# A change to a kernel

A Trainium2 kernel in Tile for eight cores. Each change is traced through the code before it is run; then its result is given, and at the end why.

## The inputs

From the reference program:

~~~python
kernel_name = 'mk_adaln_d1_jaxref_r8_395dfc'
_drawn_inputs = setup_float32
def setup_float32(seed: int=0):
    np.random.seed(seed)
    _w = jnp.asarray
    def _L0_attn_setup():
        import jax, jax.numpy as jnp
        import numpy as np
        HEADS = 16
        KV_HEADS = 4
        DIM_HEAD = 64
        SCALE = DIM_HEAD ** (-0.5)
        def _rotate_half(x):
            x1, x2 = jnp.split(x, 2, axis=-1)
            return jnp.concatenate((-x2, x1), axis=-1)
        def _rope_freqs(n, d):
            inv_freq = 1.0 / 10000.0 ** (jnp.arange(0, d, 2, dtype=jnp.float32) / d)
            freqs = jnp.einsum('i,j->ij', jnp.arange(n, dtype=jnp.float32), inv_freq)
            return jnp.concatenate((freqs, freqs), axis=-1)
        key = jax.random.key(0)
        ks = jax.random.split(key, 4)
        b, n, dim = (2, 256, 128)
        inner = HEADS * DIM_HEAD
        s = dim ** (-0.5)
        return {'x': jax.random.normal(ks[0], (b, n, dim), jnp.float32), 'Wq': jax.random.normal(ks[1], (dim, inner), jnp.float32) * s, 'Wkv': jax.random.normal(ks[2], (dim, DIM_HEAD * KV_HEADS * 2), jnp.float32) * s, 'Wo': jax.random.normal(ks[3], (inner, dim), jnp.float32) * s, 'bo': jnp.zeros((dim,), jnp.float32)}
    _L0_attn_in = _L0_attn_setup()
    def _L0_ffn_setup():
        import jax, jax.numpy as jnp
        import numpy as np
        def _binarize(w):
            alpha = jax.lax.stop_gradient(jnp.mean(jnp.abs(w), axis=1, keepdims=True))
            bw = alpha * jnp.sign(w)
            return w + jax.lax.stop_gradient(bw - w)
        key = jax.random.key(0)
        k1, k2, k3, k4, k5 = jax.random.split(key, 5)
        D, H = (128, 512)
        x = jax.random.normal(k1, (64, 196, D), dtype=jnp.float32)
        w1 = jax.random.normal(k2, (H, D), dtype=jnp.float32) * 0.02
        b1 = jax.random.normal(k3, (H,), dtype=jnp.float32) * 0.02
        w2 = jax.random.normal(k4, (D, H), dtype=jnp.float32) * 0.02
        b2 = jax.random.normal(k5, (D,), dtype=jnp.float32) * 0.02
        return {'x': x, 'w1': w1, 'b1': b1, 'w2': w2, 'b2': b2}
    _L0_ffn_in = _L0_ffn_setup()
    _L0_c = _w((lambda *s: np.random.randn(*s).astype(np.float32) * 0.05)(16, 128))
    _L0_wmod = _w((lambda *s: np.random.randn(*s).astype(np.float32) * 0.05)(128, 6 * 128) * 128 ** (-0.5))
    _d = {'L0_attn_x': _L0_attn_in['x'], 'L0_attn_Wq': _L0_attn_in['Wq'], 'L0_attn_Wkv': _L0_attn_in['Wkv'], 'L0_attn_Wo': _L0_attn_in['Wo'], 'L0_attn_bo': _L0_attn_in['bo'], 'L0_ffn_w1': _L0_ffn_in['w1'], 'L0_ffn_b1': _L0_ffn_in['b1'], 'L0_ffn_w2': _L0_ffn_in['w2'], 'L0_ffn_b2': _L0_ffn_in['b2'], 'L0_c': _L0_c, 'L0_wmod': _L0_wmod}
    _x0 = _d['L0_attn_x']
    _d['L0_attn_x'] = jax.random.normal(jax.random.fold_in(jax.random.key(0), 1), (16, 256, 128), dtype=_x0.dtype)
    del _x0
    return _d
def setup_float32(seed=0):
    import zlib
    import numpy as np
    out = dict(_drawn_inputs(seed))
    spreads = {'L0_attn_bo': (0.0, 0.325)}
    factors = {'L0_ffn_w1': 6.708, 'L0_ffn_b1': 8.0, 'L0_ffn_w2': 6.502, 'L0_ffn_b2': 8.0}
    for name, (base, spread) in spreads.items():
        noise = np.random.default_rng([zlib.crc32(name.encode()), seed]).standard_normal(out[name].shape)
        drawn = base * np.exp(spread * noise) if base else spread * noise
        out[name] = jnp.asarray(drawn.astype(out[name].dtype))
    for name, factor in factors.items():
        out[name] = (out[name] * factor).astype(out[name].dtype)
    return out
def setup_inputs():
    return {k: jnp.asarray(v).astype(jnp.bfloat16) for k, v in setup_float32(0).items()}
~~~

## The kernel

This version passes the check below.

~~~python
import numpy as np
import ml_dtypes
import concourse.bass as bass
import concourse.tile as tile
from concourse import mybir
from concourse.libnrt import (
    PhysicalAddress,
    get_dma_mask_from_physical,
    logical_to_physical_core_id,
)
AF = mybir.ActivationFunctionType
OP = mybir.AluOpType
BF = mybir.dt.bfloat16
F32 = mybir.dt.float32
AX = mybir.AxisListType
EPS = 1e-5
LO, HI = 1e-20, 1e20
ET = mybir.EngineType
ORDER = """
stat0:V mex:A msl:V mm:P fl0:P rs0:A xn0:V mcp:V gate:G dga:G cb1:G tx0:P fl2:P fl3:P ht0:V q0.1:P ra0.1:A
stat1:V rs1:A sg2:A q0.0:P r0.0:V fl1:P u0_0:P ur0_0:V u0_1:P ur0_1:V u0_23:P ur0_23:V gap:P gabc:A q1.1:P
ra1.1:A q1.0:P r1.0:V q2.1:P r2.1:V sg1:A kp0_23:P xn1:G tx1:P ht1:V q2.0:P r2.0:V kc0_23:A s2.1.1:P e2.1.1:A
q3.1:P r3.1:V rg0.1:G q3.0:P ra3.0:A rg3.0:G ab1:V al:G q4.0:P ra4.0:A rg4.0:G s2.1.0:P e2.1.0:A u1_23:P
ur1_23:V u1_01:P ur1_01:V s3.1.0:P e3.1.0:A q7.0:P r7.0:V s3.1.1:P e3.1.1:A kp1_23:P kc1_23:V s3.0.1:P
e3.0.1:A ab2:V ag:G vp0:P vc0:A s3.0.0:P e3.0.0:A q6.0:P r6.0:V s2.0.1:P e2.0.1:A vp1:P vc1:V p3.1:P rc3.1:V
rg1.1:G kp0_0:P kc0_0:A s2.0.0:P e2.0.0:A p3.0:P rc3.0:V nm3.0:V s7.0.0:P e7.0.0:A kp0_1:P kc0_1:V q5.0:P
r5.0:V s0.1.1:P e0.1.1:A q5.1:P r5.1:V s0.0.1:P e0.0.1:A p2.0:P rc2.0:V nm2.0:V s0.0.0:P e0.0.0:A w2a0:G
tw20:P cw20:V s0.1.0:P e0.1.0:A kp1_01:P kc1_01:V s1.0.0:P e1.0.0:A wog0:G q7.1:P r7.1:V s1.0.1:P e1.0.1:A
na3.1:A ng3.1:G p0.0:P rc0.0:V nm0.0:V s1.1.1:P e1.1.1:A s4.0.1:P e4.0.1:A q6.1:P r6.1:V q4.1:P r4.1:V
s1.1.0:P e1.1.0:A tw1:P s5.0.0:P e5.0.0:A p1.0:P rc1.0:V na1.0:A w2a1:G s5.0.1:P e5.0.1:A cw1:V p1.1:P rc1.1:V
na1.1:A s4.0.0:P e4.0.0:A tw21:P cw21:V p2.1:P rc2.1:V nm2.1:V s6.0.1:P e6.0.1:A p5.0:P rc5.0:V na5.0:A
t2.0+:P oc2.0+:V wog1:G s6.0.0:P e6.0.0:A p4.0:P s7.0.1:P e7.0.1:A ng1.1:G rc4.0:V nm4.0:V t2.1+:P oc2.1+:V
s7.1.0:P e7.1.0:A p6.0:P rc6.0:V nm6.0:V s5.1.0:P e5.1.0:A ng5.0:G t4.0+:P oc4.0+:V s4.1.0:P e4.1.0:A p0.1:P
s5.1.1:P e5.1.1:A ng1.0:G t0.0+:P oc0.0+:V p7.0:P rc7.0:V nm7.0:V s4.1.1:P e4.1.1:A bgd:G wb0:P wo2.0+:P
t1.1:P oc1.1:A s6.1.0:P e6.1.0:A rc0.1:V nm0.1:V p5.1:P rc5.1:V na5.1:A ng5.1:G s6.1.1:P e6.1.1:A t0.1:P
oc0.1:V p4.1:P rc4.1:V nm4.1:V s7.1.1:P e7.1.1:A tbl:A t6.0+:P oc6.0+:V wo0.0+:P st2_0:V pw0:G xc0:A p6.1:P
rc6.1:V nm6.1:V wb2:P wo6.0+:P wo4.0+:P p7.1:P rc7.1:V na7.1:A ng7.1:G t4.1+:P oc4.1+:A st2_2:V pw2:G xc2:A
wb1:P wo1.1:P wo2.1+:P wo0.1:P hb2:P h2_0:V t2_0:P fb0:P st2_1:V xc1:A pw1:G hh0:V wb3:P wo4.1+:P t6.1+:P
h2_1:G ck:V hb0:P hp0:P h2_2:V oc6.1+:V t2_2:P wo6.1+:P hh2:V t2_1:P hp2:P st2_3:V pw3:G hh1:V gl0:A f0:P
fin0:V hb1:P xc3:A h2_3:V hp1:P bp:P bs:V fb2:P fb1:P gl2:A f2:P fin2:V hb3:P LOAD t2_3:P hh3:V gl1:A f1:P
fin1:V fb3:P IF hp3:P gl3:A f3:P fin3:V
""".split()
GUARD_ENGINES = [ET.PE, ET.Activation, ET.DVE, ET.Pool, ET.SP]
WARM = 13
TAILS = 3
COMPUTE = {ET.PE, ET.Activation, ET.DVE, ET.Pool}
def input_shard_spec():
    mesh = ("core_a", "core_b", "hbm")
    return {"L0_attn_x": (mesh, None, None), "L0_c": (mesh, None)}
def _consts():
    ident = np.eye(128, dtype=np.float32)
    fold = np.zeros((128, 128), np.float32)
    for m in range(128):
        d = m if m < 64 else (m - 64 + 32) % 64
        fold[d, m] = 1.0
        fold[64 + (d + 32) % 64, m] = 1.0
    freq = 1.0 / 10000.0 ** (np.arange(0, 64, 2, dtype=np.float32) / 64)
    pos = np.array([2 * p + c for c in range(2) for p in range(128)], np.float32)
    ang = np.concatenate([freq, freq])[:, None] * pos[None, :]
    sign = np.where(np.arange(64) < 32, 1.0, -1.0)[:, None]
    table = np.concatenate([np.cos(ang), sign * np.sin(ang)], 0)
    return np.concatenate([ident, fold, table], 1).astype(ml_dtypes.bfloat16)
def kernel(tc, ins, outs):
    nc = tc.nc
    x, cin = ins["L0_attn_x"], ins["L0_c"]
    wq, wkv, wo = ins["L0_attn_Wq"], ins["L0_attn_Wkv"], ins["L0_attn_Wo"]
    w1, w2 = ins["L0_ffn_w1"], ins["L0_ffn_w2"]
    out = outs[0]
    cdram = nc.inline_tensor(_consts(), name="adaln_consts")
    with (
        tc.sbuf_pool(name="cst", bufs=1) as cst,
        tc.sbuf_pool(name="wrk", bufs=2) as wrk,
        tc.psum_pool(name="ps_s", bufs=2) as ps_s,
        tc.psum_pool(name="ps_m", bufs=3) as ps_m,
        tc.psum_pool(name="ps_o", bufs=2) as ps_o,
        tc.psum_pool(name="ps_t", bufs=1) as ps_t,
    ):
        def T(shape, dt, name):
            return cst.tile(shape, dt, name=name)
        xb = [T([128, 2, 128], BF, f"x{b}") for b in range(2)]
        con = T([128, 512], BF, "con")
        cT = T([128, 2], BF, "cT")
        wmods = T([128, 768], BF, "wmods")
        wqs = [T([128, 4, 2, 64], BF, f"wqs{g}") for g in range(4)]
        wks = T([128, 4, 2, 64], BF, "wks")
        wvs = T([128, 256], BF, "wvs")
        wos = T([128, 8, 128], BF, "wos")
        w1s = T([128, 4, 128], BF, "w1s")
        w2s = T([128, 512], BF, "w2s")
        vec = T([128, 2], BF, "vec")
        b1c = T([128, 4], BF, "b1c")
        ones = T([128, 256], BF, "ones")
        epst = T([128, 1], F32, "epst")
        mhalf = T([128, 2], F32, "mhalf")
        ident, fold, rope = con[:, 0:128], con[:, 128:256], con[:, 256:512]
        def load_wq(eng, g, d):
            eng.dma_start(out=wqs[g][:, :, d, :], in_=wq[:, g * 256:(g + 1) * 256].rearrange("k (h e) -> k h e", h=4))
        def load_wk(eng, d):
            eng.dma_start(out=wks[:, :, d, :], in_=wkv[:, 0:256].rearrange("k (h e) -> k h e", h=4))
        nc.scalar.preload_act_table_set("natural_log_exp_and_others")
        nc.sync.dma_start(out=xb[0][:], in_=x[0].rearrange("(p c) d -> p c d", c=2))
        nc.scalar.dma_start(out=cT[:], in_=cin.rearrange("b d -> d b"), allow_slow_non_contiguous=True)
        nc.sync.dma_start(out=wmods[:], in_=ins["L0_wmod"][:, :])
        nc.scalar.dma_start(out=con[:], in_=cdram[:, :])
        load_wk(nc.sync, 0)
        load_wk(nc.scalar, 1)
        load_wq(nc.sync, 0, 0)
        load_wq(nc.sync, 0, 1)
        nc.gpsimd.dma_start(out=wvs[:], in_=wkv[:, 256:512])
        nc.gpsimd.dma_start(out=xb[1][:], in_=x[1].rearrange("(p c) d -> p c d", c=2))
        nc.gpsimd.dma_start(out=w1s[:], in_=w1.rearrange("(p c) d -> p c d", c=4))
        nc.gpsimd.dma_start(out=w2s[:], in_=w2[:, :])
        for g in (1, 2, 3):
            for d in range(2):
                load_wq(nc.sync, g, d)
        nc.sync.dma_start(out=wos[:], in_=wo.rearrange("(c p) d -> p c d", p=128))
        nc.sync.dma_start(out=vec[:, 0:1], in_=ins["L0_attn_bo"].rearrange("(p o) -> p o", o=1), allow_slow_non_contiguous=True)
        nc.sync.dma_start(out=vec[:, 1:2], in_=ins["L0_ffn_b2"].rearrange("(p o) -> p o", o=1), allow_slow_non_contiguous=True)
        nc.sync.dma_start(out=b1c[:], in_=ins["L0_ffn_b1"].rearrange("(p c) -> p c", c=4))
        ex = T([128, 2], F32, "ex")
        sc = T([128, 2], BF, "sc")
        mod = T([128, 6, 2], F32, "mod")
        ca1 = T([128, 2], F32, "ca1")
        cb1 = T([128, 2], F32, "cb1")
        xn = [T([128, 2, 128], BF, f"xn{b}") for b in range(2)]
        hT = [T([128, 256], BF, f"hT{b}") for b in range(2)]
        gcl = T([128, 2, 2], F32, "gcl")
        gt = T([128, 2, 2], F32, "gt")
        bgt = T([128, 2, 2], F32, "bgt")
        dg = T([128, 2, 3, 128], BF, "dg")
        gabc = T([128, 2, 128], BF, "gabc")
        wog = [T([128, 8, 128], BF, f"wog{b}") for b in range(2)]
        al = T([128, 5], F32, "al")
        ag = T([128, 2], F32, "ag")
        junk = T([128, 512], BF, "junk")
        sg1 = T([128, 4, 128], BF, "sg1")
        sg2 = T([128, 512], BF, "sg2")
        w1T = T([128, 512], BF, "w1T")
        w2T = [T([128, 4, 128], BF, f"w2T{b}") for b in range(2)]
        lg = [T([128, 2], F32, f"lg{b}") for b in range(2)]
        w2a = [T([128, 512], BF, f"w2a{b}") for b in range(2)]
        cl = T([128, 64], F32, "cl")
        bad = T([128, 64], BF, "bad")
        bs = T([1, 1], F32, "bs")
        flag = T([1, 1], mybir.dt.int32, "flag")
        kk = T([128, 8, 256], BF, "kk")
        va = T([128, 8, 2, 65], BF, "va")
        qs = T([128, 8, 2, 4, 128], BF, "qs")
        ob = T([128, 8, 2, 256], BF, "ob")
        oT = T([128, 8, 2, 2, 128], BF, "oT")
        rcs = T([128, 8, 2, 4], F32, "rcs")
        mv = [T([128, 2, 2], F32, f"mv{b}") for b in range(2)]
        st = [T([128, 2, 6], F32, f"st{b}") for b in range(2)]
        rs = [T([128, 2], F32, f"rs{b}") for b in range(2)]
        mvt = [T([128, 2], F32, f"mvt{j}") for j in range(4)]
        stt = [T([128, 6], F32, f"stt{j}") for j in range(4)]
        rst = [T([128, 1], F32, f"rst{j}") for j in range(4)]
        vet = [T([128, 1], F32, f"vet{j}") for j in range(4)]
        x1 = [T([128, 128], F32, f"x1{j}") for j in range(4)]
        h2 = [T([128, 128], BF, f"h2{j}") for j in range(4)]
        h2T = [T([128, 128], BF, f"h2T{j}") for j in range(4)]
        hg = [T([128, 4, 128], BF, f"hg{j}") for j in range(4)]
        land = T([128, 8, 512], BF, "land")
        fin = land[:, 0, :]
        ps = {}
        pTs = {}
        left = [4] * 4
        def copy(e, out, in_):
            if e == "A":
                nc.scalar.copy(out=out, in_=in_)
            else:
                nc.vector.tensor_copy(out=out, in_=in_)
        def op_stat(e, b):
            for c in range(2):
                nc.vector.bn_stats(out=st[b][:, c, :], in_=xb[b][:, c, :])
            for c in range(2):
                nc.vector.bn_aggr(out=mv[b][:, c, :], in_=st[b][:, c, :])
        def op_rs(e, b):
            nc.scalar.activation(out=lg[b][:], in_=mv[b][:, :, 1], func=AF.Ln, bias=epst[:, 0:1])
            nc.scalar.activation(out=rs[b][:], in_=lg[b][:], func=AF.Exp, scale=-0.5)
        def op_xn(e, b):
            eng = nc.gpsimd if e == "G" else nc.vector
            for c in range(2):
                eng.tensor_scalar(out=xn[b][:, c, :], in0=xb[b][:, c, :], scalar1=mv[b][:, c, 0:1], scalar2=rs[b][:, c:c + 1], op0=OP.subtract, op1=OP.mult)
        def op_tx(e, b):
            tp = ps["tx", b] = ps_t.tile([128, 256], BF, name="tp", tag="t")
            for c in range(2):
                nc.tensor.transpose(out=tp[:, c * 128:(c + 1) * 128], in_=xn[b][:, c, :], identity=ident)
        def op_ht(e, b):
            nc.vector.tensor_scalar(out=hT[b][:], in0=ps.pop(("tx", b))[:], scalar1=ca1[:, b:b + 1], scalar2=mod[:, 0, b:b + 1], op0=OP.mult, op1=OP.add)
        def op_mex(e):
            nc.scalar.activation(out=ex[:], in_=cT[:], func=AF.Exp, scale=-1.0)
        def op_msl(e):
            nc.vector.tensor_scalar_add(out=ex[:], in0=ex[:], scalar1=1.0)
            nc.vector.reciprocal(out=ex[:], in_=ex[:])
            nc.vector.tensor_mul(out=sc[:], in0=ex[:], in1=cT[:])
        def op_mm(e):
            mps = ps["mm"] = ps_t.tile([128, 6, 2], F32, name="mps", tag="t")
            for j in range(6):
                nc.tensor.matmul(out=mps[:, j, :], lhsT=wmods[:, j * 128:(j + 1) * 128], rhs=sc[:], start=True, stop=True)
        def op_mcp(e):
            mps = ps.pop("mm")
            nc.vector.tensor_scalar_add(out=ca1[:], in0=mps[:, 1, :], scalar1=1.0)
            nc.vector.tensor_copy(out=mod[:], in_=mps[:])
        def op_u(e, b, g0, n):
            u = ps["u", b, g0] = ps_m.tile([128, n, 256], F32, name="u", tag="m")
            for k in range(n):
                nc.tensor.matmul(out=u[:, k, :], lhsT=wks[:, g0 + k].rearrange("p d e -> p (d e)"), rhs=hT[b][:], start=True, stop=True)
        def op_ur(e, b, g0, n):
            ur = ps["ur", b, g0] = wrk.tile([128, n, 256], BF, name="ur", tag="ur", bufs=5)
            nc.vector.tensor_mul(out=ur[:], in0=ps.pop(("u", b, g0))[:], in1=rope.unsqueeze(1).to_broadcast([128, n, 256]))
        def op_kp(e, b, g0, n):
            kp = ps["kp", b, g0] = ps_m.tile([128, n, 256], F32, name="kp", tag="m")
            nc.tensor.matmul(out=kp[:], lhsT=fold, rhs=ps.pop(("ur", b, g0))[:], start=True, stop=True)
        def op_kc(e, b, g0, n):
            copy(e, kk[:, 4 * b + g0:4 * b + g0 + n, :], ps.pop(("kp", b, g0))[:])
        def op_vp(e, b):
            vp = ps["vp", b] = ps_m.tile([128, 2, 256], F32, name="vp", tag="m")
            for kc in range(2):
                nc.tensor.matmul(out=vp[:, kc, :], lhsT=hT[b][:, kc * 128:(kc + 1) * 128], rhs=wvs[:], start=True, stop=True)
        def op_vc(e, b):
            copy(e, va[:, 4 * b:4 * b + 4, :, 0:64], ps.pop(("vp", b))[:].rearrange("p k (g d) -> p g k d", g=4))
        def rope4(qc):
            return rope[:, qc * 128:(qc + 1) * 128].unsqueeze(1).to_broadcast([128, 4, 128])
        def op_q(e, bg, qc):
            b, g = divmod(bg, 4)
            qp = ps["q", bg, qc] = ps_m.tile([128, 4, 128], F32, name="qp", tag="m")
            for h in range(4):
                nc.tensor.matmul(out=qp[:, h, :], lhsT=wqs[g][:, h].rearrange("p d e -> p (d e)"), rhs=hT[b][:, qc * 128:(qc + 1) * 128], start=True, stop=True)
        def op_r(e, bg, qc):
            nc.vector.tensor_mul(out=qs[:, bg, qc], in0=ps.pop(("q", bg, qc))[:], in1=rope4(qc))
        def op_ra(e, bg, qc):
            qa = ps["qa", bg, qc] = wrk.tile([128, 4, 128], BF, name="qa", tag="qa", bufs=4)
            nc.scalar.copy(out=qa[:], in_=ps.pop(("q", bg, qc))[:])
        def op_rg(e, bg, qc):
            nc.gpsimd.tensor_mul(out=qs[:, bg, qc], in0=ps.pop(("qa", bg, qc))[:], in1=rope4(qc))
        def op_s(e, bg, qc, kc):
            if (bg, qc) not in pTs:
                pTs[bg, qc] = wrk.tile([128, 2, 4, 128], BF, name="pT", tag="pT", bufs=16)
            sp = ps["s", bg, qc, kc] = ps_s.tile([128, 512], F32, name="sp", tag="s")
            nc.tensor.matmul(out=sp[:], lhsT=kk[:, bg, kc * 128:(kc + 1) * 128], rhs=qs[:, bg, qc].rearrange("p h q -> p (h q)"), start=True, stop=True)
        def op_e(e, bg, qc, kc):
            nc.scalar.activation(out=pTs[bg, qc][:, kc].rearrange("p h q -> p (h q)"), in_=ps.pop(("s", bg, qc, kc))[:], func=AF.Exp, scale=0.125)
        def op_p(e, bg, qc):
            pT = pTs.pop((bg, qc))
            op = ps["p", bg, qc] = ps_o.tile([128, 4, 65], F32, name="op", tag="o")
            for h in range(4):
                for kc in range(2):
                    nc.tensor.matmul(out=op[:, h, :], lhsT=pT[:, kc, h, :], rhs=va[:, bg, kc, :], start=kc == 0, stop=kc == 1)
        def op_rc(e, bg, qc):
            nc.vector.reciprocal(out=rcs[:, bg, qc], in_=ps["p", bg, qc][:, :, 64])
        def op_nm(e, bg, qc):
            nc.vector.tensor_mul(
                out=ob[:, bg, qc].rearrange("p (h d) -> p h d", h=4),
                in0=ps.pop(("p", bg, qc))[:, :, 0:64], in1=rcs[:, bg, qc].unsqueeze(2).to_broadcast([128, 4, 64]))
        def op_na(e, bg, qc):
            oa = ps["oa", bg, qc] = wrk.tile([128, 4, 64], BF, name="oa", tag="oa", bufs=4)
            nc.scalar.copy(out=oa[:], in_=ps["p", bg, qc][:, :, 0:64])
        def op_ng(e, bg, qc):
            nc.gpsimd.tensor_mul(
                out=ob[:, bg, qc].rearrange("p (h d) -> p h d", h=4),
                in0=ps.pop(("oa", bg, qc))[:], in1=rcs[:, bg, qc].unsqueeze(2).to_broadcast([128, 4, 64]))
        def op_fl(e, n=1):
            warm = ps_o.tile([128, 256], F32, name="warm", tag="o")
            for _ in range(n):
                nc.tensor.matmul(out=warm[:], lhsT=ones[:, 0:128], rhs=ones[:], start=True, stop=True)
        def op_t(e, bg, n, qc):
            tp = ps["t", bg, qc] = ps_t.tile([128, n, 2, 128], BF, name="tp", tag="t")
            for k in range(n):
                for j in range(2):
                    nc.tensor.transpose(out=tp[:, k, j, :], in_=ob[:, bg + k, qc, j * 128:(j + 1) * 128], identity=ident)
        def op_oc(e, bg, n, qc):
            copy(e, oT[:, bg:bg + n, qc], ps.pop(("t", bg, qc))[:])
        def op_wb(e, ch):
            b, qc = divmod(ch, 2)
            wp = ps["w", ch] = ps_m.tile([128, 128], F32, name="wp", tag="m")
            nc.tensor.matmul(out=wp[:], lhsT=ones[:, 0:128], rhs=dg[:, b, 1, :], start=True, stop=False)
            nc.tensor.matmul(out=wp[:], lhsT=ident, rhs=xb[b][:, qc, :], start=False, stop=False)
        def op_wo(e, bg, n, qc):
            for k in range(bg, bg + n):
                b, g = divmod(k, 4)
                left[2 * b + qc] -= 1
                for j in range(2):
                    nc.tensor.matmul(out=ps["w", 2 * b + qc][:], lhsT=oT[:, k, qc, j, :], rhs=wog[b][:, 2 * g + j, :], start=False, stop=j == 1 and left[2 * b + qc] == 0)
        def op_st2(e, ch):
            nc.vector.bn_stats(out=stt[ch][:], in_=ps["w", ch][:])
            nc.vector.bn_aggr(out=mvt[ch][:], in_=stt[ch][:])
            nc.vector.tensor_scalar_add(out=vet[ch][:], in0=mvt[ch][:, 1:2], scalar1=EPS)
        def op_xc(e, ch):
            copy(e, x1[ch][:], ps["w", ch][:])
        def op_pw(e, ch):
            nc.gpsimd.tensor_tensor(out=rst[ch][:], in0=vet[ch][:], in1=mhalf[:, 0:1], op=OP.pow)
        def op_h2(e, ch):
            eng = nc.gpsimd if e == "G" else nc.vector
            eng.tensor_scalar(out=h2[ch][:], in0=x1[ch][:], scalar1=mvt[ch][:, 0:1], scalar2=rst[ch][:, 0:1], op0=OP.subtract, op1=OP.mult)
        def op_t2(e, ch):
            tp = ps["t2", ch] = ps_t.tile([128, 128], BF, name="tp2", tag="t")
            nc.tensor.transpose(out=tp[:], in_=h2[ch][:], identity=ident)
        def op_hh(e, ch):
            b = ch // 2
            nc.vector.tensor_scalar(out=h2T[ch][:], in0=ps.pop(("t2", ch))[:], scalar1=cb1[:, b:b + 1], scalar2=mod[:, 3, b:b + 1], op0=OP.mult, op1=OP.add)
        def op_tbl(e):
            pass
        def op_hb(e, ch):
            pool, tag = (ps_s, "s") if e == "P" else (ps_m, "m")
            hp = ps["hp", ch] = pool.tile([128, 4, 128], F32, name="hp", tag=tag)
            nc.tensor.matmul(out=hp[:], lhsT=ident, rhs=b1c[:].unsqueeze(2).to_broadcast([128, 4, 128]), start=True, stop=False)
        def op_hp(e, ch):
            for k in range(4):
                nc.tensor.matmul(out=ps["hp", ch][:, k, :], lhsT=w1T[:, k * 128:(k + 1) * 128], rhs=h2T[ch][:], start=False, stop=k == 3)
        def op_gl(e, ch):
            nc.scalar.activation(out=hg[ch][:], in_=ps.pop(("hp", ch))[:], func=AF.Gelu)
        def op_fb(e, ch):
            pool, tag = (ps_o, "o") if e == "P" else (ps_m, "m")
            fp = ps["f", ch] = pool.tile([128, 128], F32, name="fp", tag=tag)
            nc.tensor.matmul(out=fp[:], lhsT=ones[:, 0:128], rhs=dg[:, ch // 2, 2, :], start=True, stop=False)
        def op_f(e, ch):
            for k in range(4):
                nc.tensor.matmul(out=ps["f", ch][:], lhsT=hg[ch][:, k, :], rhs=w2T[ch // 2][:, k, :], start=False, stop=k == 3)
        def op_fin(e, ch):
            nc.vector.tensor_add(out=fin[:, ch * 128:(ch + 1) * 128], in0=ps.pop(("f", ch))[:], in1=x1[ch][:])
        def op_ck(e):
            r = rcs[:].rearrange("p s q h -> p (s q h)")
            nc.vector.tensor_scalar(out=cl[:], in0=r, scalar1=LO, scalar2=HI, op0=OP.max, op1=OP.min)
            nc.vector.tensor_tensor(out=bad[:], in0=cl[:], in1=r, op=OP.not_equal)
        def op_bp(e):
            bp = ps["bp"] = ps_t.tile([128, 64], F32, name="bp", tag="t")
            nc.tensor.matmul(out=bp[:], lhsT=ones[:, 0:128], rhs=bad[:], start=True, stop=True)
        def op_bs(e):
            nc.vector.tensor_reduce(out=bs[:], in_=ps.pop("bp")[0:1, :], axis=AX.X, op=OP.add)
            nc.vector.tensor_copy(out=flag[:], in_=bs[:])
        def op_cb1(e):
            nc.gpsimd.tensor_scalar_add(out=cb1[:], in0=mod[:, 4, :], scalar1=1.0)
        def op_gate(e):
            for i, j in ((0, 2), (1, 5)):
                nc.gpsimd.tensor_scalar(out=gt[:, i, :], in0=mod[:, j, :], scalar1=0.0, scalar2=2.0, op0=OP.is_ge, op1=OP.mult)
            nc.gpsimd.tensor_scalar_add(out=gt[:], in0=gt[:], scalar1=-1.0)
            for i, j in ((0, 2), (1, 5)):
                nc.gpsimd.tensor_mul(out=gcl[:, i, :], in0=gt[:, i, :], in1=mod[:, j, :])
            nc.gpsimd.tensor_scalar_max(out=gcl[:], in0=gcl[:], scalar1=0.25)
            nc.gpsimd.tensor_mul(out=gcl[:], in0=gcl[:], in1=gt[:])
        def diag(j, b, col):
            nc.gpsimd.tensor_scalar(out=dg[:, b, j, :], in0=ident, scalar1=col, scalar2=0.0, op0=OP.mult, op1=OP.add)
        def op_dga(e):
            for b in range(2):
                diag(0, b, gcl[:, 0, b:b + 1])
        def op_gap(e):
            gap = ps["gap"] = ps_t.tile([128, 2, 128], F32, name="gap", tag="t")
            nc.tensor.matmul(out=gap[:], lhsT=ones[:, 0:128], rhs=dg[:, :, 0, :], start=True, stop=True)
        def op_gabc(e):
            copy(e, gabc[:], ps.pop("gap")[:])
        def op_wog(e, b):
            nc.gpsimd.tensor_mul(out=wog[b][:], in0=wos[:], in1=gabc[:, b, :].unsqueeze(1).to_broadcast([128, 8, 128]))
        def op_bgd(e):
            for i in range(2):
                nc.gpsimd.tensor_scalar(out=bgt[:, i, :], in0=gcl[:, i, :], scalar1=vec[:, i:i + 1], scalar2=None, op0=OP.mult)
            for b in range(2):
                diag(1, b, bgt[:, 0, b:b + 1])
                diag(2, b, bgt[:, 1, b:b + 1])
        def op_ab1(e):
            if e == "A":
                for c in range(4):
                    nc.scalar.activation(out=junk[:, c * 128:(c + 1) * 128], in_=w1s[:, c, :], func=AF.Abs, accum_out=al[:, c:c + 1])
            else:
                nc.vector.tensor_reduce(out=al[:, 0:4], in_=w1s[:], axis=AX.X, op=OP.add, apply_absolute_value=True)
        def op_ab2(e):
            if e == "A":
                nc.scalar.activation(out=junk[:], in_=w2s[:], func=AF.Abs, accum_out=al[:, 4:5])
            else:
                nc.vector.tensor_reduce(out=al[:, 4:5], in_=w2s[:], axis=AX.X, op=OP.add, apply_absolute_value=True)
        def op_sg1(e):
            nc.scalar.sign(out=sg1[:], in_=w1s[:])
        def op_sg2(e):
            nc.scalar.sign(out=sg2[:], in_=w2s[:])
        def op_al(e):
            for c in range(4):
                nc.gpsimd.tensor_scalar(out=sg1[:, c, :], in0=sg1[:, c, :], scalar1=al[:, c:c + 1], scalar2=1.0 / 128, op0=OP.mult, op1=OP.mult)
        def op_ag(e):
            nc.gpsimd.tensor_scalar(out=ag[:], in0=gcl[:, 1, :], scalar1=al[:, 4:5], scalar2=1.0 / 512, op0=OP.mult, op1=OP.mult)
        def op_w2a(e, b):
            nc.gpsimd.tensor_scalar(out=w2a[b][:], in0=sg2[:], scalar1=ag[:, b:b + 1], scalar2=0.0, op0=OP.mult, op1=OP.add)
        def op_tw1(e):
            tw = ps["tw1"] = ps_t.tile([128, 512], BF, name="tw", tag="t")
            for c in range(4):
                nc.tensor.transpose(out=tw[:, c * 128:(c + 1) * 128], in_=sg1[:, c, :], identity=ident)
        def op_cw1(e):
            copy(e, w1T[:], ps.pop("tw1")[:])
        def op_tw2(e, b):
            tw = ps["tw2", b] = ps_t.tile([128, 512], BF, name="tw", tag="t")
            for c in range(4):
                nc.tensor.transpose(out=tw[:, c * 128:(c + 1) * 128], in_=w2a[b][:].rearrange("d (p c) -> d c p", c=4)[:, c, :], identity=ident)
        def op_cw2(e, b):
            copy(e, w2T[b][:].rearrange("p c d -> p (c d)"), ps.pop(("tw2", b))[:])
        table = {}
        for b in range(2):
            for n, f in (("stat", op_stat), ("rs", op_rs), ("xn", op_xn), ("tx", op_tx), ("ht", op_ht), ("vp", op_vp), ("vc", op_vc),
                         ("wog", op_wog), ("w2a", op_w2a), ("tw2", op_tw2), ("cw2", op_cw2)):
                table[f"{n}{b}"] = (f, b)
            for g in ("0", "1", "01", "23", "2", "3"):
                for n, f in (("u", op_u), ("ur", op_ur), ("kp", op_kp), ("kc", op_kc)):
                    table[f"{n}{b}_{g}"] = (f, b, int(g[0]), len(g))
        for ch in range(4):
            for n, f in (("wb", op_wb), ("st2_", op_st2), ("xc", op_xc), ("pw", op_pw), ("h2_", op_h2), ("t2_", op_t2), ("hh", op_hh),
                         ("hb", op_hb), ("hp", op_hp), ("gl", op_gl), ("fb", op_fb), ("f", op_f), ("fin", op_fin)):
                table[f"{n}{ch}"] = (f, ch)
        for bg in range(8):
            for qc in range(2):
                u = f"{bg}.{qc}"
                for n, f in (("q", op_q), ("r", op_r), ("p", op_p), ("rc", op_rc), ("nm", op_nm), ("ra", op_ra), ("rg", op_rg), ("na", op_na), ("ng", op_ng)):
                    table[n + u] = (f, bg, qc)
                for kc in range(2):
                    table[f"s{u}.{kc}"] = (op_s, bg, qc, kc)
                    table[f"e{u}.{kc}"] = (op_e, bg, qc, kc)
                for n, f in (("t", op_t), ("oc", op_oc), ("wo", op_wo)):
                    table[n + u] = (f, bg, 1, qc)
                    table[n + u + "+"] = (f, bg, 2, qc)
        for k in range(8):
            table[f"fl{k}"] = (op_fl,)
        for n, f in (("mex", op_mex), ("msl", op_msl), ("mm", op_mm), ("mcp", op_mcp), ("tbl", op_tbl), ("ck", op_ck), ("bp", op_bp), ("bs", op_bs),
                     ("cb1", op_cb1), ("gate", op_gate), ("dga", op_dga), ("gap", op_gap), ("gabc", op_gabc), ("bgd", op_bgd), ("ab1", op_ab1), ("ab2", op_ab2),
                     ("sg1", op_sg1), ("sg2", op_sg2), ("al", op_al), ("ag", op_ag), ("tw1", op_tw1), ("cw1", op_cw1)):
            table[n] = (f,)
        def run(name, e):
            f, *args = table[name]
            f(e, *args)
        with tc.manual_schedule(engines=COMPUTE):
            nc.vector.memset(ones[:], 1.0)
            nc.vector.memset(epst[:], EPS)
            nc.gpsimd.memset(mhalf[:], -0.5)
            for b in range(2):
                nc.gpsimd.memset(va[:, 4 * b:4 * b + 4, :, 64:65], 1.0)
            op_fl("P", WARM)
            cut = ORDER.index("IF")
            for item in ORDER[:cut]:
                if item == "LOAD":
                    vals = nc.values_load(flag[0:1, 0:1], engines=GUARD_ENGINES, min_val=0, max_val=8192)
                else:
                    run(*item.split(":"))
        def exact_group(bg):
            one = bass.ds(bg, 1)
            for qc in range(2):
                for hp in range(2):
                    sx = ps_m.tile([128, 2, 256], F32, name="sx", tag="m")
                    for h in range(2):
                        nc.tensor.matmul(out=sx[:, h, :], lhsT=qs[:, one, qc, 2 * hp + h, :].rearrange("p o q -> p (o q)"), rhs=kk[:, one, :].rearrange("p o k -> p (o k)"), start=True, stop=True)
                    mx = wrk.tile([128, 2], F32, name="mx", tag="mx")
                    nc.vector.tensor_reduce(out=mx[:], in_=sx[:], axis=AX.X, op=OP.max)
                    nc.vector.tensor_scalar_mul(out=mx[:], in0=mx[:], scalar1=-0.125)
                    pq = wrk.tile([128, 2, 256], BF, name="pq", tag="pq")
                    for h in range(2):
                        nc.scalar.activation(out=pq[:, h, :], in_=sx[:, h, :], func=AF.Exp, scale=0.125, bias=mx[:, h:h + 1])
                    tp = ps_t.tile([128, 2, 2, 128], BF, name="tx", tag="t")
                    for h in range(2):
                        for kc in range(2):
                            nc.tensor.transpose(out=tp[:, h, kc, :], in_=pq[:, h, kc * 128:(kc + 1) * 128], identity=ident)
                    pt = wrk.tile([128, 2, 2, 128], BF, name="pt", tag="pt")
                    nc.vector.tensor_copy(out=pt[:], in_=tp[:])
                    ox = ps_m.tile([128, 2, 65], F32, name="ox", tag="m")
                    for h in range(2):
                        for kc in range(2):
                            nc.tensor.matmul(out=ox[:, h, :], lhsT=pt[:, h, kc, :], rhs=va[:, one, kc, :].rearrange("p o d -> p (o d)"), start=kc == 0, stop=kc == 1)
                    rx = wrk.tile([128, 2], F32, name="rx", tag="rx")
                    nc.vector.reciprocal(out=rx[:], in_=ox[:, :, 64])
                    nc.vector.tensor_mul(
                        out=ob[:, one, qc, hp * 128:(hp + 1) * 128].rearrange("p o (h d) -> p (o h) d", h=2),
                        in0=ox[:, :, 0:64], in1=rx[:].unsqueeze(2).to_broadcast([128, 2, 64]))
                tt = ps_t.tile([128, 2, 128], BF, name="tt", tag="t")
                for j in range(2):
                    nc.tensor.transpose(out=tt[:, j, :], in_=ob[:, one, qc, j * 128:(j + 1) * 128].rearrange("p o q -> p (o q)"), identity=ident)
                nc.vector.tensor_copy(out=oT[:, one, qc].rearrange("p o j q -> p (o j) q"), in_=tt[:])
        with tc.If(vals > 0):
            with tc.For_i(0, 8, 1) as bg:
                exact_group(bg)
            for ch in range(4):
                b, qc = divmod(ch, 2)
                left[ch] = 4
                op_wb("P", ch)
                op_wo("P", 4 * b, 4, qc)
                op_st2("V", ch)
                op_xc("V", ch)
                op_pw("G", ch)
                op_h2("V", ch)
                op_t2("P", ch)
                op_hh("V", ch)
            for ch in range(TAILS):
                op_hb("X", ch)
                op_hp("P", ch)
                op_gl("A", ch)
                op_fb("X", ch)
                op_f("P", ch)
                op_fin("V", ch)
        with tc.manual_schedule(engines=COMPUTE):
            for item in ORDER[cut + 1:]:
                run(*item.split(":"))
        with tc.collective(replica_groups=[list(range(8))], shared_outs=[land[:, 1:8, :]], sems=2) as cc:
            recv = cc.sems
            for arm in tc.SwitchCoreId([ET.Pool, ET.SP], n=128):
                r = arm.logical % 8
                base = arm.logical - r
                src = int(arm) % 128
                dst = logical_to_physical_core_id(base, arm.node_id_4)
                if r == 0:
                    tot = 0
                    for q in range(1, 8):
                        s = logical_to_physical_core_id(base + q, arm.node_id_4)
                        tot += bin(get_dma_mask_from_physical(s, dst)).count("1")
                    cc.wait_entry_barrier(synchronizes=[land[:, 1:8, :]])
                    pairs = out.rearrange("(r b) (p c) d -> b p r (c d)", b=2, c=2)
                    nc.sync.dma_start(out=pairs[0][:, 0, :], in_=land[:, 0, 0:256])
                    cc.wait_inc(recv[0], tot, acquire=[land[:, 1:8, 0:256]])
                    nc.sync.dma_start(out=pairs[0][:, 1:8, :], in_=land[:, 1:8, 0:256])
                    cc.wait_inc(recv[1], 2 * tot, acquire=[land[:, 1:8, 256:512]])
                    nc.sync.dma_start(out=pairs[1], in_=land[:, :, 256:512])
                else:
                    pa = PhysicalAddress.from_phys(dst, node_id=arm.node_id_4)
                    mask = get_dma_mask_from_physical(src, dst)
                    for lo, hi, sem in ((0, 256, recv[0]), (256, 384, recv[1]), (384, 512, recv[1])):
                        cc.remote_dma(land[:, r, lo:hi], fin[:, lo:hi], remote_sem=sem, pid=pa.pnc, routing_id=pa.rid, dma_engine_mask=mask)
~~~

## The check

Each version is built for the chip and then run in the instruction-level simulator with its race detector on. The run must end, and the outputs must be finite and agree with the reference within bounds. A version can fail by a data race, a semaphore race, a deadlock, NaN or inf, wrong values, a read of memory that it has not written, or a refusal by the build. The simulator fills memory that was never written with NaN and refuses most reads of bytes that still belong to an earlier tile. Tile gives a tile its slot at its first write; tiles of one tag take their slots in the order in which the code first writes them, while other ready work may be reordered; a deadlock over slots is found when the kernel is built. The race detector takes semaphore waits and drains, with what follows from them, as order. Queue order serves between TensorE's matmuls and transposes, except in the row-tile case below; on another engine it does not order a compute instruction's write after an earlier compute instruction's read, whatever the distance. It also counts as data races, when nothing orders them, two engines on one PSUM bank and 32-partition quadrant, reads included; two matmuls from different row tiles of one tiling mode into one bank and quadrant; and two Pool instructions in which different Q7 cores both read or both write the same 16 partitions, the cores being counted from each operand's start partition. A wait on an engine's compute instruction covers its earlier compute instructions. Most reads of SBUF or PSUM bytes last written under another tensor's name are refused, padding included.

## Change 1, to the kernel above

~~~diff
--- before.py
+++ after.py
@@ -17,28 +17,7 @@
 LO, HI = 1e-20, 1e20
 ET = mybir.EngineType
 ORDER = """
-stat0:V mex:A msl:V mm:P fl0:P rs0:A xn0:V mcp:V gate:G dga:G cb1:G tx0:P fl2:P fl3:P ht0:V q0.1:P ra0.1:A
-stat1:V rs1:A sg2:A q0.0:P r0.0:V fl1:P u0_0:P ur0_0:V u0_1:P ur0_1:V u0_23:P ur0_23:V gap:P gabc:A q1.1:P
-ra1.1:A q1.0:P r1.0:V q2.1:P r2.1:V sg1:A kp0_23:P xn1:G tx1:P ht1:V q2.0:P r2.0:V kc0_23:A s2.1.1:P e2.1.1:A
-q3.1:P r3.1:V rg0.1:G q3.0:P ra3.0:A rg3.0:G ab1:V al:G q4.0:P ra4.0:A rg4.0:G s2.1.0:P e2.1.0:A u1_23:P
-ur1_23:V u1_01:P ur1_01:V s3.1.0:P e3.1.0:A q7.0:P r7.0:V s3.1.1:P e3.1.1:A kp1_23:P kc1_23:V s3.0.1:P
-e3.0.1:A ab2:V ag:G vp0:P vc0:A s3.0.0:P e3.0.0:A q6.0:P r6.0:V s2.0.1:P e2.0.1:A vp1:P vc1:V p3.1:P rc3.1:V
-rg1.1:G kp0_0:P kc0_0:A s2.0.0:P e2.0.0:A p3.0:P rc3.0:V nm3.0:V s7.0.0:P e7.0.0:A kp0_1:P kc0_1:V q5.0:P
-r5.0:V s0.1.1:P e0.1.1:A q5.1:P r5.1:V s0.0.1:P e0.0.1:A p2.0:P rc2.0:V nm2.0:V s0.0.0:P e0.0.0:A w2a0:G
-tw20:P cw20:V s0.1.0:P e0.1.0:A kp1_01:P kc1_01:V s1.0.0:P e1.0.0:A wog0:G q7.1:P r7.1:V s1.0.1:P e1.0.1:A
-na3.1:A ng3.1:G p0.0:P rc0.0:V nm0.0:V s1.1.1:P e1.1.1:A s4.0.1:P e4.0.1:A q6.1:P r6.1:V q4.1:P r4.1:V
-s1.1.0:P e1.1.0:A tw1:P s5.0.0:P e5.0.0:A p1.0:P rc1.0:V na1.0:A w2a1:G s5.0.1:P e5.0.1:A cw1:V p1.1:P rc1.1:V
-na1.1:A s4.0.0:P e4.0.0:A tw21:P cw21:V p2.1:P rc2.1:V nm2.1:V s6.0.1:P e6.0.1:A p5.0:P rc5.0:V na5.0:A
-t2.0+:P oc2.0+:V wog1:G s6.0.0:P e6.0.0:A p4.0:P s7.0.1:P e7.0.1:A ng1.1:G rc4.0:V nm4.0:V t2.1+:P oc2.1+:V
-s7.1.0:P e7.1.0:A p6.0:P rc6.0:V nm6.0:V s5.1.0:P e5.1.0:A ng5.0:G t4.0+:P oc4.0+:V s4.1.0:P e4.1.0:A p0.1:P
-s5.1.1:P e5.1.1:A ng1.0:G t0.0+:P oc0.0+:V p7.0:P rc7.0:V nm7.0:V s4.1.1:P e4.1.1:A bgd:G wb0:P wo2.0+:P
-t1.1:P oc1.1:A s6.1.0:P e6.1.0:A rc0.1:V nm0.1:V p5.1:P rc5.1:V na5.1:A ng5.1:G s6.1.1:P e6.1.1:A t0.1:P
-oc0.1:V p4.1:P rc4.1:V nm4.1:V s7.1.1:P e7.1.1:A tbl:A t6.0+:P oc6.0+:V wo0.0+:P st2_0:V pw0:G xc0:A p6.1:P
-rc6.1:V nm6.1:V wb2:P wo6.0+:P wo4.0+:P p7.1:P rc7.1:V na7.1:A ng7.1:G t4.1+:P oc4.1+:A st2_2:V pw2:G xc2:A
-wb1:P wo1.1:P wo2.1+:P wo0.1:P hb2:P h2_0:V t2_0:P fb0:P st2_1:V xc1:A pw1:G hh0:V wb3:P wo4.1+:P t6.1+:P
-h2_1:G ck:V hb0:P hp0:P h2_2:V oc6.1+:V t2_2:P wo6.1+:P hh2:V t2_1:P hp2:P st2_3:V pw3:G hh1:V gl0:A f0:P
-fin0:V hb1:P xc3:A h2_3:V hp1:P bp:P bs:V fb2:P fb1:P gl2:A f2:P fin2:V hb3:P LOAD t2_3:P hh3:V gl1:A f1:P
-fin1:V fb3:P IF hp3:P gl3:A f3:P fin3:V
+stat0:V mex:A msl:V mm:P fl0:P rs0:A xn0:V mcp:V gate:G dga:G cb1:G tx0:P fl2:P fl3:P ht0:V q0.1:P ra0.1:A stat1:V rs1:A sg2:A q0.0:P r0.0:V fl1:P u0_0:P ur0_0:V u0_1:P ur0_1:V u0_23:P ur0_23:V gap:P gabc:A q1.1:P ra1.1:A q1.0:P r1.0:V q2.1:P r2.1:V sg1:A kp0_23:P xn1:G tx1:P ht1:V q2.0:P r2.0:V kc0_23:A s2.1.1:P e2.1.1:A q3.1:P r3.1:V rg0.1:G q3.0:P ra3.0:A rg3.0:G ab1:V al:G q4.0:P ra4.0:A rg4.0:G s2.1.0:P e2.1.0:A u1_23:P ur1_23:V u1_01:P ur1_01:V s3.1.0:P e3.1.0:A q7.0:P r7.0:V s3.1.1:P e3.1.1:A kp1_23:P kc1_23:V s3.0.1:P e3.0.1:A ab2:V ag:G vp0:P vc0:A s3.0.0:P e3.0.0:A q6.0:P r6.0:V s2.0.1:P e2.0.1:A vp1:P vc1:V p3.1:P rc3.1:V rg1.1:G kp0_0:P kc0_0:A s2.0.0:P e2.0.0:A p3.0:P rc3.0:V nm3.0:V s7.0.0:P e7.0.0:A kp0_1:P kc0_1:V q5.0:P r5.0:V s0.1.1:P e0.1.1:A q5.1:P r5.1:V s0.0.1:P e0.0.1:A p2.0:P rc2.0:V nm2.0:V s0.0.0:P e0.0.0:A w2a0:G tw20:P cw20:V s0.1.0:P e0.1.0:A kp1_01:P kc1_01:V s1.0.0:P e1.0.0:A wog0:G q7.1:P r7.1:V s1.0.1:P e1.0.1:A na3.1:A ng3.1:G p0.0:P rc0.0:V nm0.0:V s1.1.1:P e1.1.1:A s4.0.1:P e4.0.1:A q6.1:P r6.1:V q4.1:P r4.1:V s1.1.0:P e1.1.0:A tw1:P s5.0.0:P e5.0.0:A p1.0:P rc1.0:V na1.0:A w2a1:G s5.0.1:P e5.0.1:A cw1:V p1.1:P rc1.1:V na1.1:A s4.0.0:P e4.0.0:A tw21:P cw21:V p2.1:P rc2.1:V nm2.1:V s6.0.1:P e6.0.1:A p5.0:P rc5.0:V na5.0:A t2.0+:P oc2.0+:V wog1:G s6.0.0:P e6.0.0:A p4.0:P s7.0.1:P e7.0.1:A ng1.1:G rc4.0:V nm4.0:V t2.1+:P oc2.1+:V s7.1.0:P e7.1.0:A p6.0:P rc6.0:V nm6.0:V s5.1.0:P e5.1.0:A ng5.0:G t4.0+:P oc4.0+:V s4.1.0:P e4.1.0:A p0.1:P s5.1.1:P e5.1.1:A ng1.0:G t0.0+:P oc0.0+:V p7.0:P rc7.0:V nm7.0:V s4.1.1:P e4.1.1:A bgd:G wb0:P wo2.0+:P t1.1:P oc1.1:A s6.1.0:P e6.1.0:A rc0.1:V nm0.1:V p5.1:P rc5.1:V na5.1:A ng5.1:G s6.1.1:P e6.1.1:A t0.1:P oc0.1:V p4.1:P rc4.1:V nm4.1:V s7.1.1:P e7.1.1:A tbl:A t6.0+:P oc6.0+:V wo0.0+:P st2_0:V pw0:G xc0:A p6.1:P rc6.1:V nm6.1:V wb2:P wo6.0+:P wo4.0+:P p7.1:P rc7.1:V na7.1:A ng7.1:G t4.1+:P oc4.1+:A st2_2:V pw2:G xc2:A wb1:P wo1.1:P wo2.1+:P wo0.1:P hb2:P h2_0:V t2_0:P fb0:P st2_1:V xc1:A pw1:G hh0:V wb3:P wo4.1+:P t6.1+:P h2_1:G ck:V hb0:P hp0:P bp:P h2_2:V oc6.1+:V t2_2:P wo6.1+:P hh2:V bs:V t2_1:P hp2:P st2_3:V pw3:G hh1:V gl0:A f0:P fin0:V hb1:P xc3:A h2_3:V hp1:P fb2:P fb1:P gl2:A f2:P fin2:V hb3:P t2_3:P hh3:V gl1:A f1:P LOAD fin1:V fb3:P IF hp3:P gl3:A f3:P fin3:V
 """.split()
 GUARD_ENGINES = [ET.PE, ET.Activation, ET.DVE, ET.Pool, ET.SP]
 WARM = 13
~~~

### Trace

1. Hunk list. There is one hunk, and it rewrites the `ORDER` string on one line. Splitting on whitespace makes the line layout irrelevant, so only token positions count. Compared near the tail, three tokens move:
 - `bp:P` moves from after `hp1:P` to directly after `hp0:P`. It touches the PSUM tag "t" of `ps_t`, plus `bad` and `ones`.
 - `bs:V` moves from after `bp:P` to after `hh2:V`. It touches that "t" tile, `bs` and `flag`.
 - `LOAD` moves from after `hb3:P` to after `f1:P`, just before `fin1:V`. It touches `flag` and the registers of the five guard engines.
 No function body, shape or pool changes. The tokens before `hb0:P` read the same as before.

2. Are the moved tokens still valid Python in trace order? `op_bp` stores `ps["bp"]` and `op_bs` pops it. `bp:P` precedes `bs:V`, so there is no missing key. `vals` is assigned at `LOAD`, and `LOAD` still precedes `IF`, so `tc.If(vals > 0)` has its value. `ORDER.index("IF")` still finds the cut. This closes.

3. Data into `bp`. `op_bp` multiplies `ones` by `bad`. `bad` is written by `op_ck` through `nc.vector.tensor_tensor(out=bad[:], in0=cl[:], in1=r, op=OP.not_equal)`. The new order is `h2_1:G ck:V hb0:P hp0:P bp:P`, so `ck` is traced first and Tile makes the semaphore. `ck` reads all 64 columns of `rcs`; the last reciprocals, `rc6.1` and `rc7.1`, are earlier on the Vector engine. No byte is read before it is written.

4. Data into `LOAD`. `flag` is written by `nc.vector.tensor_copy(out=flag[:], in_=bs[:])` in `op_bs`. `bs:V` now stands before `t2_1:P`, far ahead of `LOAD`, so the loaded value has a writer. Moving `LOAD` later leaves `fin1:V` and `fb3:P` between it and `IF`. Neither touches `flag`. This closes.

5. Slots of tag "t". The pool is `tc.psum_pool(name="ps_t", bufs=1)`, and every tile in it carries `tag="t"`: one slot, one bank. `bp` is `ps_t.tile([128, 64], F32, name="bp", tag="t")`. The old sequence near the tail, each as writer, reader and next writer, was:
 - `t2_0` read by `hh0`, then `t6.1+` read by `oc6.1+`;
 - `t2_2` read by `hh2`, then `t2_1` read by `hh1`;
 - `bp` read by `bs`, then `t2_3` read by `hh3`.
 Every reader token stood before the next writer token, so one slot was enough.

6. The new sequence of first writes on "t" is `t2_0`, `t6.1+`, `bp`, `t2_2`, `t2_1`, `t2_3`. The printed segment is:
 `t6.1+:P h2_1:G ck:V hb0:P hp0:P bp:P h2_2:V oc6.1+:V t2_2:P wo6.1+:P hh2:V bs:V t2_1:P`.
 Per engine that gives:
 - PE: `t6.1+`, `hb0`, `hp0`, `bp`, `t2_2`, `wo6.1+`, `t2_1`.
 - Vector: `ck`, `h2_2`, `oc6.1+`, `hh2`, `bs`.

7. First overlap: `bp` is written while `t6.1+` is still unread by `oc6.1+`. Can this stop the kernel? `bp` waits on PE until `oc6.1+` frees the slot. Ahead of `oc6.1+` on Vector stand `ck` and `h2_2`. `ck` needs only `rcs`. `h2_2` needs `x1[2]` (from `xc2:A`), `mvt[2]` (from `st2_2:V`) and `rst[2]` (from `pw2:G`), all traced earlier and none waiting on `bp`. `oc6.1+` needs only the two-group transpose, which is already issued on PE. So the slot becomes free and `bp` runs. This overlap costs a stall and nothing else.

8. Second overlap: `t2_2` is first written while `bp` still owns the slot. The only reader of `bp` is `nc.vector.tensor_reduce(out=bs[:], in_=ps.pop("bp")[0:1, :], ...)` in `bs:V`. So the `t2_2` transpose on PE waits for `bs`.
 On Vector the next token after `oc6.1+` is `hh2`, which reads `ps.pop(("t2", 2))`, the tile written by `t2_2`. So `hh2` waits for `t2_2`. `bs` stands after `hh2` on the same engine.

9. Does that close a circle? `t2_2` (PE) waits for the release of `bp`, which waits for `bs` (Vector). `bs` waits behind `hh2` in Vector's order, and `hh2` waits for `t2_2`. The cycle is `t2_2 -> bs -> hh2 -> t2_2`, with `bufs=1` and no second bank in the pool.

10. Can the order on Vector break the circle? `bs` itself is ready once `bp` has run, so free reordering could hoist it above `hh2`. But the segment is traced within `with tc.manual_schedule(engines=COMPUTE):`, and `COMPUTE` contains `ET.PE`, `ET.Activation`, `ET.DVE` and `ET.Pool`. Read by its name and its use with a hand-written `ORDER`, that block holds each listed engine to the written order, so Vector may not run `bs` before `hh2`. Its body is not printed, so this is the one reading on which the circle rests.
 Could `t2_2` be written before `bp` instead? Tiles of one tag are first written in code order, so it could not. PE is pinned as well.

11. Could a different slot help? The pools total 2 + 3 + 2 + 1 = 8 banks, which is all of the 8 banks per partition the Trainium skill gives for PSUM. The "t" pool has one buffer and cannot borrow.

12. The remaining "t" writers: `t2_1` follows `bs:V` and `hh2:V`, and `t2_3` follows `hh1:V`. Both would be well ordered if reached.
 Tag "s": `hb2` and `hb0` fill both slots, `gl0:A` precedes `hb1`, and `gl2:A` precedes `hb3`. Tag "o": `fin0:V` precedes `fb2` and `fb1`, and `fin2:V` precedes `fb3`. Neither is altered in a way that closes another circle.

13. The later `LOAD`: `gl1` and `f1` now precede it on their engines. `f1` needs `hg[1]` from `gl1`, and `gl1` needs `hp1`, which precedes it. No wait runs back through the load.

14. Weighing. The data flow, the flag and the Python order are sound, and the first overlap on "t" resolves. The second does not: a single-slot tag holds `bp` until `bs`, which is placed behind `hh2`, the consumer of the very tile waiting for that slot. It depends on no timing or data. The forecast is a slot deadlock, found while the kernel is built; the only escape is if the manual schedule lets Vector work move.

Verdict before the run: it deadlocks (chance of passing: 7 in 100).

### Result

The version deadlocked.

~~~text
concourse.bass_interp.DeadlockException: Deadlock detected!
Tile tp2_922 (needed by I-923, InstMatmult from kernel.py::277) is waiting for a slot of tag 't' of pool 'ps_t' (bufs=1); all of that tag's slots are held by bp_918.
If the tiles on a line above must be live at the same time, raise bufs= for their tag or give some of them another tag.
Core 0, ins I-924, InstMatmult from kernel.py::263 deadlocked waiting for instruction I-923, InstMatmult from kernel.py::277 to start in instruction I-924
Core 0, ins I-925, InstMatmult from kernel.py::263 deadlocked waiting for instruction I-924, InstMatmult from kernel.py::263 to start in instruction I-925
Core 0, ins I-926, InstMatmult from kernel.py::263 deadlocked waiting for instruction I-925, InstMatmult from kernel.py::263 to start in instruction I-926
Core 0, ins I-928, InstTensorScalarPtr from kernel.py::280 deadlocked waiting for instruction I-923, InstMatmult from kernel.py::277 to complete in instruction I-928
Core 0, ins I-929, InstTensorReduce from kernel.py::309 deadlocked waiting for instruction I-928, InstTensorScalarPtr from kernel.py::280 to start in instruction I-929
Core 0, ins I-930, InstTensorCopy from kernel.py::310 deadlocked waiting for instruction I-929, InstTensorReduce from kernel.py::309 to complete in instruction I-930
Core 0, ins I-932, InstMatmult from kernel.py::277 deadlocked waiting for instruction I-923, InstMatmult from kernel.py::277 to start in instruction I-932
Core 0, ins I-932, InstMatmult from kernel.py::277 deadlocked waiting for instruction I-927, InstMatmult from kernel.py::263 to start in instruction I-932
Core 0, ins I-933, InstMatmult from kernel.py::289 deadlocked waiting for instruction I-928, InstTensorScalarPtr from /o
~~~

## Trying a fix

Step 9 found it: tp2_922 is `t2_2`, written by I-923, and bp_918 holds the slot. I-928 is `hh2`; I-929, the reduce of `bs`, waits for I-928 to start. Giving `bp` tag "o" keeps all three moves. The message is cut at I-933.

~~~diff
--- before.py
+++ after.py
@@ -304,5 +304,5 @@
             nc.vector.tensor_tensor(out=bad[:], in0=cl[:], in1=r, op=OP.not_equal)
         def op_bp(e):
-            bp = ps["bp"] = ps_t.tile([128, 64], F32, name="bp", tag="t")
+            bp = ps["bp"] = ps_o.tile([128, 64], F32, name="bp", tag="o")
             nc.tensor.matmul(out=bp[:], lhsT=ones[:, 0:128], rhs=bad[:], start=True, stop=True)
         def op_bs(e):
~~~

Tag "t" then runs `t6.1+`, `t2_2`, `t2_1`, `t2_3`, each after its predecessor's reader. Tag "o" runs `p6.1`, `p7.1`, `fb0`, `bp`, `fb2`, `fb1`, `fb3`: `bp` follows `rc7.1` and `na7.1`, `fb2` waits for `bs`, and `fb1` for `fin0`, all earlier in the order. The pools still total 8 banks. The remaining risk is a fault around the later `LOAD` that the deadlock hid, which looks small. Chance of passing: 93 in 100.

The patched version passed the check.

The run confirms that moving `bp` alone out of tag "t" cures the fault for the check, with all three token moves kept; it was not run on a chip. It adds no order on tag "t". What it gives up is small: `fb2` now takes the slot that `bp` held and so waits for `bs`, which the written order already places earlier. Moving `bs:V` to between `oc6.1+:V` and `hh2:V` is another remedy. Ahead of `oc6.1+:V` it would close another circle, since `bp` waits for that read.

## Why change 1 failed

The deciding rule comes from code and message together: in a fixed engine order, the last reader of a tile in a one-slot tag must stand ahead of anything on its engine that depends on the tag's next tile. Before the change `bs:V` directly followed `bp:P`, and `hh3`, the reader of the next tile on "t", came later. The late `LOAD` was not the fault, since the patched version keeps it.

On a chip. The build stops while the instructions are being ordered, so no program exists and nothing reaches a chip.

The trace in hindsight. The forecast was right, and step 9 decided it. Step 10 rested on the unprinted body of `manual_schedule`; the message settles that doubt, since I-929 waits for I-928 "to start". Step 7, the overlap of `bp` with the unread `t6.1+` tile, fits too: `bp_918` holds the slot, so it had obtained it. Step 11 holds for `ps_t`, which cannot grow, but `bp` could use a slot of another pool, as it does in the patched version. Step 13's later `LOAD` is borne out by the patched version, which keeps it between `f1:P` and `fin1:V`.

To carry over. When a token moves in a hand-ordered schedule, list the first writes and last reads of each one-slot tag, and check that each tile's last read precedes, on its engine, every instruction that depends on the tag's next tile, and that it waits on no other engine for such an instruction.
